# A change to a kernel

A Trainium2 kernel in raw Bass. Each change is traced through the code before it is run; then its result is given, and at the end why.

## The inputs

From the reference program:

~~~python
kernel_name = 'mk_flamingo_gated_d1_seqx_r8_191c3a'
~~~

The reference program's inputs, by name, type and shape:

~~~text
x: float32 [64, 128, 128]
ctx_1024: float32 [64, 77, 128]
g_xattn: float32 [1]
g_ffn: float32 [1]
L0_xattn_wq: float32 [128, 128]
L0_xattn_wk: float32 [128, 128]
L0_xattn_wv: float32 [128, 128]
L0_ffn_Wr: float32 [128, 8]
L0_ffn_br: float32 [8]
L0_ffn_W1: float32 [8, 128, 256]
L0_ffn_b1: float32 [8, 256]
L0_ffn_W2: float32 [8, 256, 128]
L0_ffn_b2: float32 [8, 128]
~~~

## The kernel

This version passes the check below. Parts that the changes do not touch are left out, as marked.

~~~python
from contextlib import ExitStack
import concourse.bass as bass
from concourse import mybir
ALU = mybir.AluOpType
ACT = mybir.ActivationFunctionType
AXIS_X = mybir.AxisListType.X
F32 = mybir.dt.float32
BF16 = mybir.dt.bfloat16
U32 = mybir.dt.uint32
I32 = mybir.dt.int32
EPS = 1e-5
CHUNKS = (8, 12, 12, 12, 12)
DENSE = 8
MAX_LAG = 8
SCORE_LAG = 13
OUT_LAG = 14
ROUTER_LAG = 20
def upper(ap):
    return ap.bitcast(BF16).rearrange("p (n t) -> p n t", t=2)[:, :, 1]
def clip(n, top):
    return max(0, min(n, top))
def flamingo_kernel(nc, x, ctx_t, g_xattn, g_ffn, w_att_t, w_router, b_router, w1, b1, w2, b2, out):
    B, S, D = x.shape
    NG, _, KEYS4 = ctx_t.shape
    NB = B // NG
    KEYS = KEYS4 // NB
    HEADS, DEPTH = 16, D // 16
    PER = 4
    HG = HEADS // PER
    ROWS = 128 // PER
    E = w_router.shape[1]
    HID = w1.shape[1] // E
    HC = HID // 128
    VW = DEPTH + 1
    WIDE = NB * S
    SCALE = 1.0 / float(DEPTH) ** 0.5
    assert S == 128 and D == 128 and NB == 4 and E == 8
    NC = len(CHUNKS)
    SEQ0 = [sum(CHUNKS[:c]) for c in range(NC)]
    QUADS = [(2 * n + 8) // 4 for n in CHUNKS]
    TILES = [4 * q for q in QUADS]
    QUAD0 = [sum(QUADS[:c]) for c in range(NC)]
    NQ = sum(QUADS)
    NMAX, TMAX = max(CHUNKS), max(TILES)
    SB, G0 = sum(CHUNKS), sum(CHUNKS) // NB
    assert SB + DENSE == B and all(n % NB == 0 for n in CHUNKS) and DENSE == 2 * NB
    CHUNK_OF = [c for c, n in enumerate(CHUNKS + (DENSE,)) for _ in range(n)]
    SEQ0.append(SB)
    CHUNK_OF_QUAD = [c for c in range(NC) for _ in range(QUADS[c])]
    LAST_ATT = B + OUT_LAG
    ROUTED = [SEQ0[c] + CHUNKS[c] - NB + ROUTER_LAG for c in range(NC)]
    RANKED = [t + 2 for t in ROUTED]
    PLACED = [t + 5 for t in ROUTED]
    SCATTER_AT, QUAD_AT, ADD_AT = [], [], []
    t = 0
    while len(ADD_AT) < SB:
        late = t >= LAST_ATT
        for _ in range(3 if late else 2):
            last = QUAD0[CHUNK_OF[len(ADD_AT)]] + QUADS[CHUNK_OF[len(ADD_AT)]] - 1 if len(ADD_AT) < SB else NQ
            if len(SCATTER_AT) < SB and PLACED[CHUNK_OF[len(SCATTER_AT)]] < t:
                SCATTER_AT.append(t)
            elif len(QUAD_AT) > last and QUAD_AT[last] + 3 <= t:
                ADD_AT.append(t)
        if len(QUAD_AT) < NQ and t not in RANKED:
            c = CHUNK_OF_QUAD[len(QUAD_AT)]
            whole = SEQ0[c] + CHUNKS[c]
            if len(SCATTER_AT) >= whole and SCATTER_AT[whole - 1] + (2 if late else 4) <= t:
                QUAD_AT.append(t)
        t += 1
    GATHERED = [ADD_AT[b // NB * NB + NB - 1] for b in range(SB)]
    SUM_AT = [GATHERED[b] + (2 if GATHERED[b] >= LAST_ATT else 4 + b % NB // 2) for b in range(SB)]
    assert SUM_AT == sorted(SUM_AT)
    GATED_ALL = B - NB + ROUTER_LAG
    DENSE_AT = []
    t = GATED_ALL + 1
    while len(DENSE_AT) < DENSE // NB * E:
        DENSE_AT.append(t)
        t += 2 if t < QUAD_AT[-1] else 1
    STORE_AT = [SUM_AT[NB * g + NB - 1] + 2 for g in range(G0)] + [DENSE_AT[E - 1] + 2, DENSE_AT[2 * E - 1] + 2]
    SLOTS = max(STORE_AT) + 1
    with ExitStack() as stack:
        def sb(name, shape, dt=F32):
            return stack.enter_context(nc.sbuf_tensor(name, shape, dt))
        def sem(name):
            return stack.enter_context(nc.semaphore(name))
# ... lines 86 to 170 left out
        q_dram = [nc.dram_tensor(f"q_dram{i}", [128, 4, WIDE], BF16).ap() for i in range(2)]
        k_dram = [nc.dram_tensor(f"k_dram{i}", [ROWS, 4, HG, KEYS4], BF16).ap() for i in range(2)]
        nm_dram = [nc.dram_tensor(f"nm_dram{i}", [128 // 2, S], BF16).ap() for i in range(2)]
        xs_dram = [nc.dram_tensor(f"xs_dram{i}", [TMAX * 128, 2 * D], BF16).ap() for i in range(2)]
        ys_dram = [nc.dram_tensor(f"ys_dram{i}", [TMAX * 128, D], F32).ap() for i in range(2)]
        flat = "p a b -> p (a b)"
        b2_rows, b2_rest = (back[k][:].rearrange(flat)[0:96, 0:E * D] for k in range(2))
        def bank(name):
            return stack.enter_context(nc.psum_tensor(name, [128, 512], F32))
# ... lines 180 to 187 left out
        def per(name, n):
            return [sem(f"{name}{i}") for i in range(n)]
# ... lines 190 to 218 left out
        s_rt, s_gexp, s_place = sem("routing_step"), sem("gap_exp_made"), sem("places_of_experts_made")
        s_relu, s_ys, s_half, s_sum = sem("hidden_made"), sem("ys_made"), sem("first_output_added"), sem("second_output_added")
        p_k, p_xT1, p_q, p_v, p_nm = (sem("pe_" + n) for n in ("k", "xT1", "q", "v", "max_turned"))
        p_max, p_st, p_pv, p_oT = (sem("pe_" + n) for n in ("max_scores", "scores", "values", "o_turned"))
        p_xT2, p_rt, p_rank, p_hid, p_y = (sem("pe_" + n) for n in ("xT2", "router", "ranks", "hidden", "y"))
        CHOSEN, BOTH, GATED, ROUTE = 12, 14, 18, 33
        FILLS = 12
        SIZES = CHUNKS + (DENSE,)
        def active(s):
            return 0 <= s < B
        def group_on(g):
            return 0 <= g < NG
        def place_of(b):
            c = CHUNK_OF[b]
            return c, b - SEQ0[c]
        def quads_at(s):
            return [q for q in range(NQ) if QUAD_AT[q] == s]
        def quads_before(s):
            return len([q for q in range(NQ) if QUAD_AT[q] < s])
        def ranks_before(s):
            return len([c for c in range(NC) if RANKED[c] < s])
        def max_to(b, h):
            return (max_bank, score_bank[0], score_bank[1], y_bank)[h] if b < NB else max_bank
        def dense_before(s):
            return len([n for n in range(len(DENSE_AT)) if DENSE_AT[n] < s])
        def two_banks(q):
            return QUAD_AT[q] >= GATED_ALL
        def dense_at(s):
            return [n for n in range(len(DENSE_AT)) if DENSE_AT[n] == s]
        def slots(slot):
            for t in range(SLOTS):
                slot(t)
        block = stack.enter_context(nc.Block())
        @block.sync
        def _(sp):
            x_g = x.rearrange("(g i) s d -> g s i d", i=NB)
            out_g = out.rearrange("(g i) s d -> g s i d", i=NB)
            def load_x(g):
                sp.dma_start(xs_all[:, NB * g:NB * (g + 1), :], x_g[g]).then_inc(s_x[g], 16)
            def load_ctx(g):
                if g >= 2:
                    sp.wait_ge(p_v, g - 1)
                sp.dma_start(ctx_in[g % 2][:], ctx_t[g]).then_inc(s_ctx[g % 2], 16)
            def store_k(g):
                sp.wait_ge(s_klo, g + 1)
                if g >= 2:
                    sp.wait_ge(s_kst[(g - 2) % 3], 16 * PER * ((g - 2) // 3 + 1))
                for t, half in ((0, 0), (2, 0), (1, 1)):
                    sp.dma_start(k_dram[g % 2][:, t, :, :].rearrange("p h n -> h p n"), k_hl[g % 2][:, half, :]
                                 ).then_inc(s_kw[g % 2], 16)
# ... lines 269 to 282 left out
            def store_q(g):
                sp.wait_ge(s_qlo, g + 1)
                if g >= 2:
                    sp.wait_ge(s_qst[(g - 2) % 3], 16 * ((g - 2) // 3 + 1))
                sp.dma_start(q_dram[g % 2][:, 0:2, :], q_hl[g % 2][:, 0:1, :].to_broadcast(
                    [128, 2, WIDE])).then_inc(s_qw[g % 2], 16)
                sp.dma_start(q_dram[g % 2][:, 2, :], q_hl[g % 2][:, 1, :]).then_inc(s_qw[g % 2], 16)
            def stack_q(g):
                sp.wait_ge(s_qw[g % 2], 32 * (g // 2 + 1))
                if g >= 3:
                    sp.wait_ge(p_st, HG * NB * (g - 2))
                sp.dma_start(q_st[g % 3][:], q_dram[g % 2].rearrange("(h p) t n -> (p t) h n", h=HG)
                             ).then_inc(s_qst[g % 3], 16)
            def store_max(g, half):
                sp.wait_ge(s_nmT, 2 * g + half + 1)
                sp.dma_start(nm_dram[half], nmT[:]).then_inc(s_nw[half], 16)
            def stack_max(g, half):
                sp.wait_ge(s_nw[half], 16 * (g + 1))
                sp.dma_start(q_st[g % 3][3::16, :, half * 2 * S:(half + 1) * 2 * S],
                             nm_dram[half].rearrange("(a h i) q -> a h (i q)", a=2 * PER, h=HG)).then_inc(s_nst[half][g % 3], 16)
            def load_tiles(q):
                c = CHUNK_OF_QUAD[q]
                sp.wait_ge(s_scat[c], 32 * CHUNKS[c])
                if q >= 3:
                    sp.wait_ge(p_hid, 2 * (q - 2))
                first = 512 * (q - QUAD0[c])
                for h in range(2):
                    sp.dma_start(xsT[q % 3][:, h, :], xs_dram[c % 2][first:first + 512, h * D:(h + 1) * D],
                                 transpose=True).then_inc(s_xs[q % 3], 16)
            def store_out(g):
                if g < G0:
                    sp.wait_ge(s_sum, NB * (g + 1))
                else:
                    sp.wait_ge(s_dsum, NB * E * (g - G0 + 1))
                sp.dma_start(out_g[g], xs_all[:, NB * g:NB * (g + 1), :]).then_inc(s_out, 16)
            def slot(t):
                u, r = t // NB, t % NB
                if r == 0 and group_on(u - 3):
                    store_max(u - 3, 1)
                if r == 0 and group_on(u - 1):
                    store_k(u - 1)
                if r == 1 and group_on(u - 3):
                    stack_max(u - 3, 1)
                if r == 1 and group_on(u - 1):
                    stack_k(u - 1)
                if r == 2 and group_on(u - 2):
                    store_max(u - 2, 0)
                if r == 2 and group_on(u - 1):
                    store_q(u - 1)
                if r == 2 and group_on(u + 2):
                    load_x(u + 2)
                if r == 2 and u >= 2 and group_on(u):
                    load_ctx(u)
                if r == 3 and group_on(u - 2):
                    stack_max(u - 2, 0)
                if r == 3 and group_on(u - 1):
                    stack_q(u - 1)
                for g in range(NG):
                    if t == STORE_AT[g]:
                        store_out(g)
                for q in quads_at(t + 1):
                    load_tiles(q)
            load_x(0)
# ... lines 346 to 352 left out
        def _(pe):
            mm = nc.tensor.matmul
            def seq_cut(b, width):
                return slice((b % NB) * width, (b % NB + 1) * width)
            def project_k(g):
                pe.wait_ge(s_ctx[g % 2], 16 * (g // 2 + 1))
                if g >= 4:
                    pe.wait_ge(s_xT2, clip(g - 3, NG))
                elif g >= 1:
                    pe.wait_ge(s_v, g)
                mm(group_bank[:, 0:KEYS4], wk_sb, ctx_in[g % 2][:], start=True, stop=True).then_inc(p_k, 1)
            def turn_x1(g):
                pe.wait_ge(s_klo, g + 1)
                pe.wait_ge(s_xn1, NB * (g + 1))
                for i in range(NB):
                    last = nc.tensor.transpose(group_bank[:, i * S:(i + 1) * S], xn1[:, i, :], ident[:])
                last.then_inc(p_xT1, 1)
            def project_q(g):
                pe.wait_ge(s_xT1, g + 1)
                mm(group_bank[:], wq_sb, xT1[:], start=True, stop=True).then_inc(p_q, 1)
            def project_v(g):
                pe.wait_ge(s_qlo, g + 1)
                for i in range(NB):
                    last = mm(group_bank[0:KEYS, i * D:(i + 1) * D], ctx_in[g % 2][:, i * KEYS:(i + 1) * KEYS], wv_sb,
                              start=True, stop=True, skip_group_check=True)
                last.then_inc(p_v, 1)
            def turn_x2(g):
                pe.wait_ge(s_v, clip(g + 4, NG))
                if g + 4 > NG:
                    pe.wait_ge(s_xT2, g)
                pe.wait_ge(s_xn2, NB * (g + 1))
                for i in range(NB):
                    last = nc.tensor.transpose(group_bank[:, i * S:(i + 1) * S], xn2[:, i, :], ident[:])
                last.then_inc(p_xT2, 1)
            def max_scores(b, h):
                g = b // NB
                if b % NB == 0 and h == 0:
                    pe.wait_ge(s_qst[g % 3], 16 * (g // 3 + 1))
                    pe.wait_ge(s_kst[g % 3], 16 * PER * (g // 3 + 1))
                n = HG * b + h + 1 - (HG if b < NB else 1)
                if n > 0:
                    pe.wait_ge(s_max, n)
                if h == 2 and b % NB == 0 and g >= 3:
                    pe.wait_ge(s_logit, g - 2)
                mm(max_to(b, h)[:, 0:PER * KEYS], q_st[g % 3][:, h, seq_cut(b, S)],
                   k_st[g % 3][:, h, b % NB, :, :].rearrange("p j k -> p (j k)"), start=True, stop=True,
                   skip_group_check=True).then_inc(p_max, 1)
            def turn_max(g, half):
                pe.wait_ge(s_nm, 2 * (2 * g + half + 1))
                b = NB * (g + 2) + 2 * half + 1 - OUT_LAG
                if active(b):
                    pe.wait_ge(s_onorm, b + 1)
                nc.tensor.transpose(o_bank[:].bitcast(BF16)[0:64, 0:S], nm_hl[:].rearrange("p j t c -> p (j t c)"),
                                    ident_b[:]).then_inc(p_nm, 1)
            def scores(b, h):
                g = b // NB
                if b % NB == 0 and h == 0:
                    pe.wait_ge(s_nst[0][g % 3], 16 * (g // 3 + 1))
                if b % NB == 2 and h == 0:
                    pe.wait_ge(s_nst[1][g % 3], 16 * (g // 3 + 1))
                if HG * b + h >= 2:
                    pe.wait_ge(s_exp, HG * b + h - 1)
                for j in range(PER):
                    last = mm(score_bank[h % 2][0:KEYS, j * S:(j + 1) * S], k_st[g % 3][:, h, b % NB, j, :],
                              q_st[g % 3][:, h, seq_cut(b, S)], start=True, stop=True, skip_group_check=True)
                last.then_inc(p_st, 1)
            def values(b, h):
                g = b // NB
                if h == 0:
                    pe.wait_ge(s_v, g + 1)
                    if b:
                        pe.wait_ge(s_oT, b)
                    else:
                        pe.wait_ge(s_ozero, 1)
                pe.wait_ge(s_exp, HG * b + h + 1)
                for j in range(PER):
                    last = mm(oT_bank[ROWS * j:ROWS * j + VW, h * S:(h + 1) * S], v_cols[g % 3][:, b % NB, h * PER + j, :],
                              probs[h][:, j * S:(j + 1) * S], start=True, stop=True, skip_group_check=True)
                last.then_inc(p_pv, 1)
            def turn_o(b, t):
                pe.wait_ge(s_oT, b + 1)
                if t % NB == 0 and group_on(t // NB - 3):
                    pe.wait_ge(s_nmT, 2 * (t // NB - 2))
                if t % NB == 2 and group_on(t // NB - 2):
                    pe.wait_ge(s_nmT, 2 * (t // NB - 2) + 1)
                if b:
                    pe.wait_ge(s_onorm, b)
                for h in range(HG):
                    last = nc.tensor.transpose(o_bank[:, h * S:(h + 1) * S], oT[:, h * S:(h + 1) * S], ident[:])
                last.then_inc(p_oT, 1)
            def route(g, t):
                if g == 0:
                    pe.wait_ge(s_bias, 16 * 3)
                pe.wait_ge(s_max, clip(HG * (t - MAX_LAG) + 2, HG * B))
                if g:
                    pe.wait_ge(s_logit, g)
                pe.wait_ge(s_xT2, g + 1)
                for i in range(NB):
                    last = mm(max_bank[:, router_out][:, i * E:(i + 1) * E], xT2[:, i * S:(i + 1) * S], wr_sb[:],
                              start=True, stop=True, skip_group_check=True)
                last.then_inc(p_rt, 1)
            def ranks(c):
                n = CHUNKS[c]
                pe.wait_ge(s_rt, ROUTE * c + BOTH)
                if quads_before(RANKED[c]):
                    pe.wait_ge(s_ys, quads_before(RANKED[c]))
                o = y_bank[:, 0:(n + 1) * E]
                mm(o, before_b[:], both[:, 0:n + 1, :].rearrange("p n e -> p (n e)"), start=True, stop=False,
                   skip_group_check=True)
                for k in range(n):
                    last = mm(o[:, (k + 1) * E:], ones_sq[:], both[:, k:k + 1, :].to_broadcast([128, n - k, E]),
                              start=False, stop=(k == n - 1), skip_group_check=True)
                last.then_inc(p_rank, 1)
            held = {}
            def name_weights(q):
                c = CHUNK_OF_QUAD[q]
                at_tile = 4 * (q - QUAD0[c])
                if at_tile == 0:
                    pe.wait_ge(s_rt, ROUTE * (c + 1))
                _, held[q] = nc.values_load_multi_w_load_instructions(
                    tile_w[c % 2][0:1, at_tile:at_tile + 4], engines=[mybir.EngineType.PE], min_val=0,
                    max_val=(E - 1) * HID, skip_runtime_bounds_check_because="DVE clamps the expert's number to 0..7")
            def hidden_part(q, half):
                k = 2 * q + half
                if half == 0:
                    pe.wait_ge(s_xs[q % 3], 32 * (q // 3 + 1))
                if q == 0 and half == 0:
                    pe.wait_ge(s_wlo, 2)
                    pe.wait_ge(s_b2s, 5)
                if two_banks(q) and half:
                    pe.wait_ge(s_xT2, NG)
                    pe.wait_ge(s_relu, k - 1)
                elif two_banks(q) and two_banks(q - 1):
                    pe.wait_ge(s_relu, k - 1)
                elif k:
                    pe.wait_ge(s_relu, k)
                to = group_bank if two_banks(q) and half else hidden_bank
                w_hi, tiles = upper(w1_sb[:]), xsT[q % 3]
                for t in range(2 * half, 2 * half + 2):
                    w = held[q][t]
                    cut = slice(t * 128, (t + 1) * 128)
                    for m in range(HC):
                        o = to[:, ((t % 2) * HC + m) * 128:((t % 2) * HC + m + 1) * 128]
                        at_w = bass.ds(w + m * 128, 128)
                        mm(o, w_hi[:, at_w], tiles[:, 0, cut], start=True, stop=False, skip_group_check=True)
                        mm(o, w1_lo[:, at_w], tiles[:, 0, cut], start=False, stop=False, skip_group_check=True)
                        last = mm(o, w_hi[:, at_w], tiles[:, 1, cut], start=False, stop=True, skip_group_check=True)
                last.then_inc(p_hid, 1)
            def rows_out(q):
                pe.wait_ge(s_relu, 2 * q + 2)
                if q:
                    pe.wait_ge(s_ys, q)
                if ranks_before(QUAD_AT[q] + 1):
                    pe.wait_ge(s_place, ranks_before(QUAD_AT[q] + 1))
                for t in range(4):
                    w = held[q][t]
                    o = y_bank[:, t * 128:(t + 1) * 128]
                    mm(o, ones_b[:], b2_split[:, bass.ds(w, 128)], start=True, stop=False, skip_group_check=True)
                    for m in range(HC):
                        last = mm(o, hidden[:, (2 * q + t // 2) % 4, t % 2, m, :], w2_sb[:, bass.ds(w + m * 128, 128)],
                                  start=False, stop=(m == HC - 1), skip_group_check=True)
                last.then_inc(p_y, 1)
                del held[q]
            def dense_units(n):
                g, e = G0 + n // E, n % E
                if n == 0:
                    pe.wait_ge(s_exp, HG * B)
                if e == 0:
                    pe.wait_ge(s_dlo, n // E + 1)
                if n:
                    pe.wait_ge(s_drelu, HC * n)
                w_hi = upper(w1_sb[:])
                for m in range(HC):
                    cut = slice(e * HID + m * 128, e * HID + (m + 1) * 128)
                    mm(score_bank[m][:], w_hi[:, cut], dense_rows[g % 2][:, 0, :], start=True, stop=False,
                       skip_group_check=True)
                    mm(score_bank[m][:], w1_lo[:, cut], dense_rows[g % 2][:, 0, :], start=False, stop=False,
                       skip_group_check=True)
                    mm(score_bank[m][:], w_hi[:, cut], dense_rows[g % 2][:, 1, :], start=False, stop=True,
                       skip_group_check=True).then_inc(p_dhid, 1)
            def dense_out(n):
                e = n % E
                to = (oT_bank, o_bank)[n % 2]
                pe.wait_ge(s_drelu, HC * (n + 1))
                if n == 0:
                    pe.wait_ge(s_oT, B)
                if n == 1:
                    pe.wait_ge(s_onorm, B)
                    pe.wait_ge(s_nmT, 2 * NG)
                if n >= 2:
                    pe.wait_ge(s_dsum, NB * (n - 1))
                for i in range(NB):
                    o = to[:, i * D:(i + 1) * D]
                    mm(o, ones_b[:], b2_split[:, e * HID:e * HID + D], start=True, stop=False, skip_group_check=True)
                    for m in range(HC):
                        last = mm(o, dense_hidden[n % 2][:, m, i * S:(i + 1) * S],
                                  w2_sb[:, (e * HC + m) * D:(e * HC + m + 1) * D], start=False, stop=(m == HC - 1),
                                  skip_group_check=True)
                last.then_inc(p_dy, 1)
            def slot(t):
                u, r = t // NB, t % NB
                mx, sc, ob = t - MAX_LAG, t - SCORE_LAG, t - OUT_LAG
                for q in quads_at(t):
                    name_weights(q)
                if r == 0 and group_on(u - 3):
                    turn_max(u - 3, 1)
                if r == 2 and group_on(u - 2):
                    turn_max(u - 2, 0)
                if active(sc):
                    scores(sc, 0)
                if active(mx):
                    max_scores(mx, 0)
                if r == 0 and group_on(u - 1):
                    project_k(u - 1)
                if r == 2 and group_on(u - 1):
                    project_q(u - 1)
                for n in dense_at(t):
                    dense_units(n)
                for q in quads_at(t):
                    hidden_part(q, 0)
                if active(sc):
                    scores(sc, 1)
                if active(mx):
                    max_scores(mx, 1)
                if active(ob):
                    turn_o(ob, t)
                if r == 0 and group_on(u - 5):
                    route(u - 5, t)
                for q in quads_at(t - 1):
                    rows_out(q)
                if active(sc):
                    values(sc, 0)
                    scores(sc, 2)
                if active(mx):
                    max_scores(mx, 2)
                if r == 1 and group_on(u - 1):
                    turn_x1(u - 1)
                if r == 3 and group_on(u - 1):
                    project_v(u - 1)
                if active(sc):
                    values(sc, 1)
                    scores(sc, 3)
                if active(mx):
                    max_scores(mx, 3)
                if active(sc):
                    values(sc, 2)
                for n in dense_at(t - 1):
                    dense_out(n)
                for q in quads_at(t):
                    hidden_part(q, 1)
                if r == 3 and group_on(u - 4):
                    turn_x2(u - 4)
                for c in range(NC):
                    if t == RANKED[c]:
                        ranks(c)
                if active(sc):
                    values(sc, 3)
            pe.wait_ge(s_wa, 16)
            pe.wait_ge(s_ident, 2)
            slots(slot)
        @block.scalar
        def _(act):
            copy = nc.scalar.copy
            def clear_k(i):
                copy(k_st[i][:].rearrange("p h i j k -> p (h i) (j k)"), zeros_b[:, None, 0:KEYS4].to_broadcast(
                    [128, HG * NB, KEYS4])).then_inc(s_kzero, 1)
            def turned_max(g, half):
                k = 2 * g + half
                act.wait_ge(p_nm, k + 1)
                if k:
                    act.wait_ge(s_nw[(k - 1) % 2], 16 * ((k - 1) // 2 + 1))
                copy(nmT[:], o_bank[:].bitcast(BF16)[0:64, 0:S]).then_inc(s_nmT, 1)
            def output_rows(b):
                act.wait_ge(p_pv, HG * (b + 1))
                if b:
                    act.wait_ge(p_oT, b)
                copy(oT[:], oT_bank[:]).then_inc(s_oT, 1)
            def exp_scores(b, h):
                act.wait_ge(p_st, HG * b + h + 1)
                if b:
                    act.wait_ge(p_pv, HG * (b - 1) + h + 1)
                nc.scalar.activation(probs[h][:], score_bank[h % 2][0:KEYS, :], ACT.Exp, scale=SCALE).then_inc(s_exp, 1)
            def k_high(g):
                act.wait_ge(p_k, g + 1)
                if g >= 2:
                    act.wait_ge(s_kw[g % 2], 48 * (g // 2))
                copy(k_hl[g % 2][:, 0, :], group_bank[:, 0:KEYS4]).then_inc(s_khi, 1)
            def q_high(g):
                act.wait_ge(p_q, g + 1)
                if g >= 2:
                    act.wait_ge(s_qw[g % 2], 32 * (g // 2))
                copy(q_hl[g % 2][:, 0, :], group_bank[:]).then_inc(s_qhi, 1)
            def turned_x1(g):
                act.wait_ge(p_xT1, g + 1)
                if g:
                    act.wait_ge(p_q, g)
                copy(xT1[:], group_bank[:]).then_inc(s_xT1, 1)
            def v_columns(g):
                act.wait_ge(p_v, g + 1)
                if g == 0:
                    act.wait_ge(s_fill, FILLS)
                if g >= 3:
                    act.wait_ge(p_pv, HG * NB * (g - 2))
                copy(v_cols[g % 3][:, :, :, 0:DEPTH], group_bank[0:KEYS, :].rearrange(
                    "p (i h d) -> p i h d", i=NB, h=HEADS)).then_inc(s_v, 1)
            def turned_x2(g):
                act.wait_ge(p_xT2, g + 1)
                if g:
                    act.wait_ge(p_rt, g)
                copy(xT2[:], group_bank[:]).then_inc(s_xT2, 1)
            def rows_high(g):
                c, i = place_of(NB * g)
                act.wait_ge(s_xn2, NB * (g + 1))
                if i == 0 and c < 2:
                    act.wait_ge(s_b2s, 5)
                if i == 0 and c >= 2:
                    act.wait_ge(s_scat[c - 2], 32 * CHUNKS[c - 2])
                copy(rows[c % 2][:, i:i + NB, 0:D], xn2[:]).then_inc(s_rhi, 1)
            held = {}
            def name_biases(q):
                c = CHUNK_OF_QUAD[q]
                at_tile = 4 * (q - QUAD0[c])
                if at_tile == 0:
                    act.wait_ge(s_rt, ROUTE * (c + 1))
                if q == 0:
                    act.wait_ge(s_b1c, 16)
                _, held[q] = nc.values_load_multi_w_load_instructions(
                    tile_b[c % 2][0:1, at_tile:at_tile + 4], engines=[mybir.EngineType.Activation], min_val=0,
                    max_val=(E - 1) * HC, skip_runtime_bounds_check_because="DVE clamps the expert's number to 0..7")
            def relu(q, half):
                k = 2 * q + half
                act.wait_ge(p_hid, k + 1)
                if q >= 2:
                    act.wait_ge(p_y, q - 1)
                of = group_bank if two_banks(q) and half else hidden_bank
                for i in range(2):
                    for m in range(HC):
                        j = i * HC + m
                        last = nc.scalar.activation(
                            hidden[:, k % 4, i, m, :], of[:, j * 128:(j + 1) * 128], ACT.Relu,
                            bias=b1_cols[:, bass.ds(held[q][2 * half + i] + m, 1)])
                last.then_inc(s_relu, 1)
            def outputs(q):
                act.wait_ge(p_y, q + 1)
                if q >= 2:
                    act.wait_ge(s_yst[q % 2], 16 * (q // 2))
                copy(ys[q % 2][:].rearrange("p t d -> p (t d)"), y_bank[:]).then_inc(s_ys, 1)
# ... lines 700 to 708 left out
            def gap_exponent(c):
                n = SIZES[c]
                act.wait_ge(s_rt, ROUTE * c + CHOSEN)
                nc.scalar.activation(gap_exp[:, 0:n], gap[:, 0:n], ACT.Exp).then_inc(s_gexp, 1)
            def b2_part(k):
                halves = b2_split[:].rearrange("p (e t d) -> p e t d", e=E, t=2)[:, :, 0, :]
                r = slice(32 * k, 32 * k + 1)
                part = (upper(b2_rows[r, :]), upper(b2_rest[r, :]), b2_rows[r, :])[k]
                act.wait_ge(s_fill, FILLS)
                act.wait_ge(s_b2s, 2)
                copy(halves[r], part.rearrange("p (e d) -> p e d", e=E)).then_inc(s_b2s, 1)
            def dense_rows_high(g):
                act.wait_ge(s_xT2, g + 1)
                act.wait_ge(s_qw[g % 2], 32 * (NG // 2))
                copy(dense_rows[g % 2][:, 0, :], xT2[:]).then_inc(s_dhi, 1)
# ... lines 724 to 733 left out
            def slot(t):
# ... lines 735 to 758 left out
                if r == 2 and group_on(u - 2):
                    turned_max(u - 2, 0)
                if active(ob):
                    output_rows(ob)
                for q in quads_at(t - 2):
                    store_y(q)
                for n in dense_at(t):
                    dense_relu(n)
                if active(sc):
                    exp_scores(sc, 0)
                if r == 0 and group_on(u - 1):
                    k_high(u - 1)
                if r == 2 and group_on(u - 1):
                    q_high(u - 1)
                for q in quads_at(t):
                    name_biases(q)
                    relu(q, 0)
                if active(sc):
                    exp_scores(sc, 1)
                for q in quads_at(t - 1):
                    outputs(q)
                if active(sc):
                    exp_scores(sc, 2)
                if r == 1 and group_on(u - 1):
                    turned_x1(u - 1)
                if r == 3 and group_on(u - 1):
                    v_columns(u - 1)
                if active(sc):
                    exp_scores(sc, 3)
                for q in quads_at(t):
                    relu(q, 1)
                if r == 3 and group_on(u - 4):
# ... lines 791 to 819 left out
        def _(dve):
            V = nc.vector
            def stats1_of(b):
                dve.wait_ge(s_x[b // NB], 16)
                if b:
                    dve.wait_ge(s_mv1, b)
                V.bn_stats(stats1[:], xs_all[:, b, :]).then_inc(s_bn1, 1)
            def mean_var1(b):
                g, i = b // NB, b % NB
                dve.wait_ge(s_bn1, b + 1)
                if i == 0 and g >= 2:
                    dve.wait_ge(s_xn1, NB * (g - 1))
                V.bn_aggr(mv1[g % 2][:, i, :], stats1[:]).then_inc(s_mv1, 1)
            def var_eps1(g):
                dve.wait_ge(s_mv1, NB * (g + 1))
                if g >= 2:
                    dve.wait_ge(s_rstd1, g - 1)
                V.tensor_scalar_add(ve1[g % 2][:], mv1[g % 2][:, :, 1], EPS).then_inc(s_ve1, 1)
            def normed1(g):
                dve.wait_ge(s_rstd1, g + 1)
                if g:
                    dve.wait_ge(p_xT1, g)
                for i in range(NB):
                    V.tensor_scalar(xn1[:, i, :], xs_all[:, NB * g + i, :], mv1[g % 2][:, i, 0:1],
                                    rstd1[g % 2][:, i:i + 1], ALU.subtract, ALU.mult).then_inc(s_xn1, 1)
            def stats2_of(b):
                dve.wait_ge(s_x1, b + 1)
                if b:
                    dve.wait_ge(s_mv2, b)
                V.bn_stats(stats2[:], xs_all[:, b, :]).then_inc(s_bn2, 1)
            def mean_var2(b):
                g, i = b // NB, b % NB
                dve.wait_ge(s_bn2, b + 1)
                if i == 0 and g >= 2:
                    dve.wait_ge(s_xn2, NB * (g - 1))
                V.bn_aggr(mv2[g % 2][:, i, :], stats2[:]).then_inc(s_mv2, 1)
            def var_eps2(g):
                dve.wait_ge(s_mv2, NB * (g + 1))
                if g >= 2:
                    dve.wait_ge(s_rstd2, g - 1)
                V.tensor_scalar_add(ve2[g % 2][:], mv2[g % 2][:, :, 1], EPS).then_inc(s_ve2, 1)
            def normed2(g):
                dve.wait_ge(s_rstd2, g + 1)
                if g:
                    dve.wait_ge(p_xT2, g)
                    dve.wait_ge(s_rlo, clip(g, G0))
                for i in range(NB):
                    V.tensor_scalar(xn2[:, i, :], xs_all[:, NB * g + i, :], mv2[g % 2][:, i, 0:1],
                                    rstd2[g % 2][:, i:i + 1], ALU.subtract, ALU.mult).then_inc(s_xn2, 1)
            def rows_low(g):
                c, i = place_of(NB * g)
                dve.wait_ge(s_rhi, g + 1)
                V.tensor_tensor(rows[c % 2][:, i:i + NB, D:2 * D], xn2[:], rows[c % 2][:, i:i + NB, 0:D],
                                ALU.subtract).then_inc(s_rlo, 1)
            def k_low(g):
                dve.wait_ge(s_khi, g + 1)
                V.tensor_tensor(k_hl[g % 2][:, 1, :], group_bank[:, 0:KEYS4], k_hl[g % 2][:, 0, :],
                                ALU.subtract).then_inc(s_klo, 1)
            def q_low(g):
                dve.wait_ge(s_qhi, g + 1)
                V.tensor_tensor(q_hl[g % 2][:, 1, :], group_bank[:], q_hl[g % 2][:, 0, :],
                                ALU.subtract).then_inc(s_qlo, 1)
            def head_max(b, h):
                g, i = b // NB, b % NB
                dve.wait_ge(p_max, HG * b + h + 1)
                if i % 2 == 0 and h == 0 and g:
                    dve.wait_ge(s_nm, 2 * (2 * g - 1 + i // 2))
                V.tensor_reduce(neg_max[:, i // 2, :, h, i % 2], max_to(b, h)[:, 0:PER * KEYS].rearrange(
                    "p (j k) -> p j k", j=PER), AXIS_X, ALU.max, negate=True).then_inc(s_max, 1)
# ... lines 889 to 908 left out
            def add_attention(b):
                if b == 0:
                    dve.wait_ge(s_tanh, 1)
                dve.wait_ge(s_xn1, NB * (b // NB + 1))
                dve.wait_ge(s_onorm, b + 1)
                V.scalar_tensor_tensor(out=xs_all[:, b, :], in0=o_norm[:].rearrange("p h d -> p (h d)"),
                                       scalar=tanh_g[:, 0:1], in1=xs_all[:, b, :], op0=ALU.mult,
                                       op1=ALU.add).then_inc(s_x1, 1)
            def make_logits(g):
                c, i = place_of(NB * g)
                dve.wait_ge(p_rt, g + 1)
                if i == 0 and c:
                    dve.wait_ge(s_rt, ROUTE * (c - 1) + 6)
                V.tensor_tensor(logits[:, i:i + NB, :], max_bank[:, router_out].rearrange("p (i e) -> p i e", i=NB),
                                br_sb[:, None, :].to_broadcast([128, NB, E]), ALU.add).then_inc(s_logit, 1)
# ... lines 924 to 950 left out
            def choose_both(c):
                n, r = CHUNKS[c], ROUTE * c + CHOSEN
                if c:
                    dve.wait_ge(p_rank, c)
                V.memset(both[:, n, :], 0.0).then_inc(s_rt, 1)
                dve.wait_ge(s_rt, r + 1)
                V.tensor_tensor(both[:, 0:n, :], chosen[0][:, 0:n, :], chosen[1][:, 0:n, :], ALU.add).then_inc(s_rt, 1)
# ... lines 958 to 970 left out
            def gates_of_all():
                first, second = (gate[k][NC % 4][:, 0:DENSE].unsqueeze(2).to_broadcast([128, DENSE, E]) for k in range(2))
                dve.wait_ge(s_rt, ROUTE * NC + CHOSEN + 4)
                V.tensor_tensor(placed[0][:, 0:DENSE, :], chosen[0][:, 0:DENSE, :], first, ALU.mult).then_inc(s_gall, 1)
                V.tensor_tensor(placed[1][:, 0:DENSE, :], chosen[1][:, 0:DENSE, :], second, ALU.mult).then_inc(s_gall, 1)
                dve.wait_ge(s_gall, 2)
                V.tensor_tensor(gate_all[:], placed[0][:, 0:DENSE, :], placed[1][:, 0:DENSE, :], ALU.add).then_inc(s_gall, 1)
            def dense_rows_low(g):
                dve.wait_ge(s_dhi, g - G0 + 1)
                V.tensor_tensor(dense_rows[g % 2][:, 1, :], xT2[:], dense_rows[g % 2][:, 0, :],
                                ALU.subtract).then_inc(s_dlo, 1)
            def dense_add(n):
                g, e = G0 + n // E, n % E
                y = (oT_bank, o_bank)[n % 2]
                dve.wait_ge(p_dy, n + 1)
                if n == 0:
                    dve.wait_ge(s_gall, 3)
                if e == 0:
                    dve.wait_ge(s_xn2, NB * (g + 1))
                else:
                    dve.wait_ge(s_dsum, NB * n)
                for i in range(NB):
                    to = xs_all[:, NB * g + i, :]
                    V.scalar_tensor_tensor(out=to, in0=y[:, i * D:(i + 1) * D],
                                           scalar=gate_all[:, NB * g + i - SB, e:e + 1], in1=to, op0=ALU.mult,
                                           op1=ALU.add).then_inc(s_dsum, 1)
            def count_tiles(c):
                n, r = CHUNKS[c], ROUTE * c + GATED
                ranks = y_bank[:, 0:(n + 1) * E].rearrange("p (n e) -> p n e", e=E)
                dve.wait_ge(p_rank, c + 1)
                dve.wait_ge(s_rt, r)
                V.tensor_tensor(more_rows[:, :, 0:n], ranks[:, n, :].unsqueeze(2).to_broadcast([128, E, n]),
                                tile_rows[:, None, 0:n].to_broadcast([128, E, n]), ALU.is_gt).then_inc(s_rt, 1)
                dve.wait_ge(s_rt, r + 1)
                V.tensor_reduce(n_tiles[:], more_rows[:, :, 0:n], AXIS_X, ALU.add).then_inc(s_rt, 1)
                dve.wait_ge(s_rt, r + 2)
                V.tensor_tensor(tile_end_parts[:], upto[:], n_tiles[:, None, :].to_broadcast([128, E, E]),
                                ALU.mult).then_inc(s_rt, 1)
                dve.wait_ge(s_rt, r + 3)
                V.tensor_reduce(tile_end[:], tile_end_parts[:], AXIS_X, ALU.add).then_inc(s_rt, 1)
                dve.wait_ge(s_rt, r + 4)
                V.tensor_tensor(row0[:], tile_end[:], n_tiles[:], ALU.subtract).then_inc(s_rt, 1)
                dve.wait_ge(s_rt, r + 5)
                V.scalar_tensor_tensor(out=place[:, 0:n, :], in0=row0[:, None, :].to_broadcast([128, n, E]),
                                       scalar=128.0, in1=ranks[:, 0:n, :], op0=ALU.mult,
                                       op1=ALU.add).then_inc(s_place, 1)
            def find_places(c, k):
                n, r = CHUNKS[c], ROUTE * c + GATED + 5 + 3 * k
                if k == 0:
                    dve.wait_ge(s_place, c + 1)
                V.tensor_tensor(placed[k][:, 0:n, :], chosen[k][:, 0:n, :], place[:, 0:n, :], ALU.mult).then_inc(s_rt, 1)
                dve.wait_ge(s_rt, r + 1)
                V.tensor_reduce(at_f[k][:, 0:n], placed[k][:, 0:n, :], AXIS_X, ALU.add).then_inc(s_rt, 1)
                dve.wait_ge(s_rt, r + 2)
                if c >= 4:
                    for g in range(SEQ0[c - 4] // NB, SEQ0[c - 3] // NB):
                        dve.wait_ge(s_back[g], 16 * 2 * NB)
                V.tensor_copy(at[k][c % 4][:, 0:n], at_f[k][:, 0:n]).then_inc(s_rt, 1)
            def name_experts(c):
                T, r = TILES[c], ROUTE * c + GATED + 11
                V.tensor_tensor(past[:, 0:T, :], tile_no[:, 0:T].unsqueeze(2).to_broadcast([128, T, E]),
                                tile_end[:, None, :].to_broadcast([128, T, E]), ALU.is_ge).then_inc(s_rt, 1)
                dve.wait_ge(s_rt, r + 1)
                V.tensor_reduce(past_sum[:, 0:T], past[:, 0:T, :], AXIS_X, ALU.add).then_inc(s_rt, 1)
                dve.wait_ge(s_rt, r + 2)
                if c >= 2:
                    dve.wait_ge(p_hid, 2 * QUAD0[c - 1])
                if c >= 2:
                    dve.wait_ge(s_relu, 2 * QUAD0[c - 1])
                V.tensor_scalar(tile_b[c % 2][:, 0:T], past_sum[:, 0:T], E - 1.0, float(HC), ALU.min,
                                ALU.mult).then_inc(s_rt, 1)
                V.tensor_scalar(tile_w[c % 2][:, 0:T], past_sum[:, 0:T], E - 1.0, float(HID), ALU.min,
                                ALU.mult).then_inc(s_rt, 1)
            def add_experts(b):
                g = b // NB
                c, i = place_of(b)
                to = xs_all[:, b, :]
                dve.wait_ge(s_back[g], 16 * 2 * NB)
                dve.wait_ge(s_rt, ROUTE * c + GATED)
                V.scalar_tensor_tensor(out=to, in0=back[0][:, b % 16, :], scalar=gate[0][c % 4][:, i:i + 1], in1=to,
                                       op0=ALU.mult, op1=ALU.add).then_inc(s_half, 1)
                dve.wait_ge(s_half, b + 1)
                V.scalar_tensor_tensor(out=to, in0=back[1][:, b % 16, :], scalar=gate[1][c % 4][:, i:i + 1], in1=to,
                                       op0=ALU.mult, op1=ALU.add).then_inc(s_sum, 1)
            def split_experts(part):
                half = slice(part * (E * HID // 2), (part + 1) * (E * HID // 2))
                dve.wait_ge(s_w, 16 * 8)
                V.tensor_tensor(w1_lo[:, half], w1_sb[:, half], upper(w1_sb[:])[:, half],
                                ALU.subtract).then_inc(s_wlo, 1)
            def routing_step(c, step):
                if step == 0:
                    choose(c, 0)
                if step == 1:
                    choose(c, 1)
                    choose_both(c)
                if step == 2:
                    make_gates(c)
                if step == 3:
                    count_tiles(c)
                if step == 4:
                    find_places(c, 0)
                    find_places(c, 1)
                if step == 5:
                    name_experts(c)
            def slot(t):
                u, r = t // NB, t % NB
                mx, ob = t - MAX_LAG, t - OUT_LAG
                if r == 1 and group_on(u - 1):
                    normed1(u - 1)
                if r == 3 and group_on(u - 4):
                    normed2(u - 4)
                if active(mx):
                    head_max(mx, 0)
                if r == 0 and 0 <= u - 5 < G0:
                    rows_low(u - 5)
                if r == 0 and G0 <= u - 5 < NG:
                    dense_rows_low(u - 5)
                if active(t):
                    stats1_of(t)
                if active(mx):
                    head_max(mx, 1)
                if r == 0 and group_on(u - 1):
                    k_low(u - 1)
                if r == 2 and group_on(u - 1):
                    q_low(u - 1)
                if r == 0 and group_on(u - 5):
                    make_logits(u - 5)
                if active(ob):
                    heads_normed(ob)
                if active(mx):
                    head_max(mx, 2)
                if active(t):
                    mean_var1(t)
                if active(ob):
                    add_attention(ob)
                    stats2_of(ob)
                for b in range(SB):
                    if SUM_AT[b] == t:
                        add_experts(b)
                for n in dense_at(t - 1):
                    dense_add(n)
                if active(mx):
                    head_max(mx, 3)
                if active(ob):
                    mean_var2(ob)
                if r == 3 and group_on(u):
                    var_eps1(u)
                if r % 2 == 1 and group_on(u - 2):
                    max_halves(u - 2, r // 2)
                if r == 1 and group_on(u - 4):
                    var_eps2(u - 4)
                if t in (33, 34):
                    split_experts(t - 33)
                for c in range(NC):
                    if ROUTED[c] <= t <= PLACED[c]:
                        routing_step(c, t - ROUTED[c])
                if t == GATED_ALL:
                    choose(NC, 0)
                    choose(NC, 1)
                    make_gates(NC)
                    gates_of_all()
            V.memset(zeros_b[:], 0.0).then_inc(s_zeros, 1)
            V.memset(oT_bank[:], 0.0).then_inc(s_ozero, 1)
            slots(slot)
        @block.gpsimd
        def _(pool):
            G = nc.gpsimd
            def rstd1_of(g):
                pool.wait_ge(s_ve1, g + 1)
                if g >= 2:
                    pool.wait_ge(s_xn1, NB * (g - 1))
                G.tensor_tensor(rstd1[g % 2][:], ve1[g % 2][:], power[:], ALU.pow).then_inc(s_rstd1, 1)
            def rstd2_of(g):
                pool.wait_ge(s_ve2, g + 1)
                if g >= 2:
                    pool.wait_ge(s_xn2, NB * (g - 1))
                G.tensor_tensor(rstd2[g % 2][:], ve2[g % 2][:], power[:], ALU.pow).then_inc(s_rstd2, 1)
            def keep_pace(t, n, k):
                if t < LAST_ATT:
                    pool.wait_ge(p_st, clip(HG * (t - SCORE_LAG) + 2 * n + k, HG * B))
                elif k == 0:
                    if n == 0:
                        pool.wait_ge(p_hid, 2 * quads_before(t))
                    if n == 1:
                        pool.wait_ge(p_hid, 2 * quads_before(t) + len(quads_at(t)))
                    if n >= 2:
                        pool.wait_ge(p_y, quads_before(t))
                    if dense_before(t):
                        pool.wait_ge(p_dhid, HC * dense_before(t))
            def scatter(b, n):
                c, i = place_of(b)
                if i == 0:
                    if c < 2:
                        pool.wait_ge(s_clear[c], 16 * 8)
                    pool.wait_ge(s_rt, ROUTE * (c + 1))
                    pool.wait_ge(s_rlo, (SEQ0[c] + CHUNKS[c]) // NB)
                    if c >= 2:
                        for q in range(QUAD0[c - 1] - 3, QUAD0[c - 1]):
                            pool.wait_ge(s_xs[q % 3], 32 * (q // 3 + 1))
                for k in range(2):
                    keep_pace(SCATTER_AT[b], n, k)
                    G.indirect_dma_start(out=xs_dram[c % 2], out_offset=bass.IndirectOffsetOnAxis(
                        ap=at[k][c % 4][:, i:i + 1], axis=0), in_=rows[c % 2][:, i, :],
                        in_offset=None).then_inc(s_scat[c], 16)
            def gather(b, n):
                g = b // NB
                c, i = place_of(b)
                if i == 0:
                    last = QUAD0[c] + QUADS[c] - 1
                    for q in (last - 1, last):
                        pool.wait_ge(s_yst[q % 2], 16 * (q // 2 + 1))
                if b % NB == 0 and g >= 4:
                    pool.wait_ge(s_sum, NB * (g - 3))
                for k in range(2):
                    keep_pace(ADD_AT[b], n, k)
                    G.indirect_dma_start(out=back[k][:, b % 16, :], out_offset=None,
                                         in_=ys_dram[c % 2][0:TILES[c] * 128, :],
                                         in_offset=bass.IndirectOffsetOnAxis(ap=at[k][c % 4][:, i:i + 1], axis=0)
                                         ).then_inc(s_back[g], 16)
            def split_bias(of, rest, done):
                pool.wait_ge(s_bias, 16 * 3)
                G.tensor_tensor(rest, of, upper(of), ALU.subtract).then_inc(done, 1)
                pool.wait_ge(done, 1)
                G.tensor_tensor(of[64:96], rest[64:96], upper(rest[64:96]), ALU.subtract).then_inc(done, 1)
                pool.wait_ge(done, 2)
            def slot(t):
                u, r = t // NB, t % NB
                if r == 0 and group_on(u - 1):
                    rstd1_of(u - 1)
                if r == 2 and group_on(u - 4):
                    rstd2_of(u - 4)
                if t == 14:
                    split_bias(b2_rows, b2_rest, s_b2s)
                n = 0
                for b in range(SB):
                    if SCATTER_AT[b] == t:
                        scatter(b, n)
                        n += 1
                for b in range(SB):
                    if ADD_AT[b] == t:
                        gather(b, n)
                        n += 1
            G.memset(ones_k[:], 1.0).then_inc(s_ones, 1)
            G.memset(k_st[0][:], 0.0).then_inc(s_kzero0, 1)
# ... lines 1215 to 1240 left out
def kernel(x, ctx_1024, g_xattn, g_ffn, L0_xattn_wq, L0_xattn_wk, L0_xattn_wv, L0_ffn_Wr, L0_ffn_br,
# ... lines 1242 to 1247 left out
    B, K, D = ctx.shape
    E, _, H = np.asarray(L0_ffn_W1).shape
# ... lines 1250 to 1263 left out
    aps = [nc.dram_tensor(k, v.shape, mybir.dt.from_np(v.dtype), kind="ExternalInput").ap()
           for k, v in arrays.items()]
    out = nc.dram_tensor("out", x.shape, F32, kind="ExternalOutput").ap()
# ... lines 1267 to 1270 left out
~~~

## The check

Each version is built for the chip and then run in the instruction-level simulator with its race detector on. The run must end, and the outputs must be finite and agree with the reference within bounds. A version can fail by a data race, a semaphore race, a deadlock, NaN or inf, wrong values, a read of memory that it has not written, or a refusal by the build. The simulator fills memory that was never written with NaN and refuses most reads of bytes that still belong to an earlier tile.

## Change 1, to the kernel above

~~~diff
--- before.py
+++ after.py
@@ -498,21 +498,22 @@
                         mm(o, w1_lo[:, at_w], tiles[:, 0, cut], start=False, stop=False, skip_group_check=True)
                         last = mm(o, w_hi[:, at_w], tiles[:, 1, cut], start=False, stop=True, skip_group_check=True)
                 last.then_inc(p_hid, 1)
-            def rows_out(q):
-                pe.wait_ge(s_relu, 2 * q + 2)
-                if q:
+            def rows_out(q, half):
+                pe.wait_ge(s_relu, 2 * q + half + 1)
+                if half == 0 and q:
                     pe.wait_ge(s_ys, q)
-                if ranks_before(QUAD_AT[q] + 1):
+                if half == 0 and ranks_before(QUAD_AT[q] + 1):
                     pe.wait_ge(s_place, ranks_before(QUAD_AT[q] + 1))
-                for t in range(4):
+                for t in range(2 * half, 2 * half + 2):
                     w = held[q][t]
                     o = y_bank[:, t * 128:(t + 1) * 128]
                     mm(o, ones_b[:], b2_split[:, bass.ds(w, 128)], start=True, stop=False, skip_group_check=True)
                     for m in range(HC):
                         last = mm(o, hidden[:, (2 * q + t // 2) % 4, t % 2, m, :], w2_sb[:, bass.ds(w + m * 128, 128)],
                                   start=False, stop=(m == HC - 1), skip_group_check=True)
-                last.then_inc(p_y, 1)
-                del held[q]
+                if half:
+                    last.then_inc(p_y, 1)
+                    del held[q]
             def dense_units(n):
                 g, e = G0 + n // E, n % E
                 if n == 0:
@@ -579,12 +580,14 @@
                 if r == 0 and group_on(u - 5):
                     route(u - 5, t)
                 for q in quads_at(t - 1):
-                    rows_out(q)
+                    rows_out(q, 0)
                 if active(sc):
                     values(sc, 0)
                     scores(sc, 2)
                 if active(mx):
                     max_scores(mx, 2)
+                for q in quads_at(t - 1):
+                    rows_out(q, 1)
                 if r == 1 and group_on(u - 1):
                     turn_x1(u - 1)
                 if r == 3 and group_on(u - 1):
@@ -1075,12 +1078,11 @@
             def slot(t):
                 u, r = t // NB, t % NB
                 mx, ob = t - MAX_LAG, t - OUT_LAG
+                sums = [b for b in range(SB) if SUM_AT[b] == t]
+                if active(mx):
+                    head_max(mx, 0)
                 if r == 1 and group_on(u - 1):
                     normed1(u - 1)
-                if r == 3 and group_on(u - 4):
-                    normed2(u - 4)
-                if active(mx):
-                    head_max(mx, 0)
                 if r == 0 and 0 <= u - 5 < G0:
                     rows_low(u - 5)
                 if r == 0 and G0 <= u - 5 < NG:
@@ -1089,6 +1091,8 @@
                     stats1_of(t)
                 if active(mx):
                     head_max(mx, 1)
+                if r == 3 and group_on(u - 4):
+                    normed2(u - 4)
                 if r == 0 and group_on(u - 1):
                     k_low(u - 1)
                 if r == 2 and group_on(u - 1):
@@ -1104,13 +1108,14 @@
                 if active(ob):
                     add_attention(ob)
                     stats2_of(ob)
-                for b in range(SB):
-                    if SUM_AT[b] == t:
-                        add_experts(b)
+                for b in sums[0::2]:
+                    add_experts(b)
                 for n in dense_at(t - 1):
                     dense_add(n)
                 if active(mx):
                     head_max(mx, 3)
+                for b in sums[1::2]:
+                    add_experts(b)
                 if active(ob):
                     mean_var2(ob)
                 if r == 3 and group_on(u):
~~~

### Trace

1. The diff by hunk.
 - PE `rows_out(q, half)`: now two calls. It touches `y_bank`, `hidden`, and the waits on `s_relu`, `s_ys`, `s_place`; `p_y` and `del held[q]` happen only at half 1.
 - PE `slot`: half 0 stays before `values(sc, 0)`, and half 1 moves after `max_scores(mx, 2)`.
 - DVE `slot`: `head_max(mx, 0)` now precedes `normed1`. `normed2` moves after `head_max(mx, 1)`.
 - DVE `slot`: `sums` lists the sequences of the slot. `sums[0::2]` runs before `dense_add`, and `sums[1::2]` after `head_max(mx, 3)`. This touches `xs_all`, `back`, `s_half`, `s_sum`.

2. `rows_out`, data. Half 0 waits `s_relu >= 2q+1` and reads `hidden[:, (2q)%4]`; half 1 waits 2q+2 and reads `(2q+1)%4`. For q=0 the values are 1 and 2; for q=5, 11 and 12; for q=37, 75 and 76. `relu(q, half)` adds one at the end of its activations, so each half reads finished data. Reuse of a `hidden` slot waits `p_y >= q-1`, which still arrives after half 1 of q-2, and the skill's tensor page says matmuls complete in program order. That closes the overwrite.

3. `rows_out`, bank. Could anything use `y_bank` between the halves? Only `scores` (score banks), `values` (`oT_bank`) and `max_scores(mx, 2)` run there. `max_to` names `y_bank` only for h=3 and b<4, in slots 8 to 11, before any quad. `outputs(q)` waits `p_y >= q+1`, so ACT reads only after half 1. Each tile's `start=True` clears bits over the bank, not data (the skill's PSUM page), and earlier tiles of that bank are already complete sums. No fault here.

4. Does the later half 1 close a cycle? ACT waits in `outputs(q)` after `exp_scores(sc, 1)`. PE must first pass `values(sc, 0)` and `scores(sc, 2)`, which need `s_exp >= HG*sc+1`, made by `exp_scores(sc, 0)` ahead of `outputs`. `max_scores(mx, 2)` needs `head_max(mx, 1)`, and at group starts `make_logits`; its DVE predecessors `k_low` and `q_low` need `k_high` and `q_high`, both ahead of `outputs` on ACT. `rows_low` needs `rows_high`, whose call is in left-out lines. The printed part shows no cycle.

5. The moved norms. `normed1` (r=1) now follows `head_max(mx, 0)`, which needs `max_scores(mx, 0)`; PE reaches that before `turn_x1`, the consumer of `s_xn1`. `normed2` (r=3) needs `s_rstd2`, `p_xT2`, `s_rlo` from earlier slots, and `turn_x2` waits for it after `max_scores(mx, 3)`, which needs `head_max(mx, 2)`, still later than `normed2` on DVE. `mean_var2` still follows it in the slot. These reorderings hold.

6. `add_experts`: how many sequences share a slot? `SUM_AT` adds `4 + b % NB // 2` before `LAST_ATT`, which puts two in a slot, but a flat 2 from `LAST_ATT` on, which puts all four members of a group in one slot, since `GATHERED` is equal across the group. B = 56 + 8 = 64, so `LAST_ATT` = 78.

7. The schedule by hand. `ROUTED` = 24, 36, 48, 60, 72; `RANKED` = 26, 38, 50, 62, 74; `PLACED` = 29, 41, 53, 65, 77; `QUADS` = 6, 8, 8, 8, 8.
 - Chunk 0: scatters 30–33, quads 37, 39–43, gathers 46–49. Sums pair up in slots 51–54.
 - Chunk 1: scatters 42–47, quads 51–58, gathers from 61. Sequences 8 to 17 go in 61–65; in 66–71 chunk 3's scatters take both places, so 18 and 19 are at 72. Group 16–19 sums at 76 and 77.
 - Chunk 2: scatters 54–59, quads 63–70, gathers from 73. 20–23 finish at 74 (sums 78, 79), 24–27 at 76 (sums 80, 81), and 28, 29 are at 77.
 - From 78 on, chunk 4's twelve scatters take three places a slot, 78–81. Sequences 30 and 31 are gathered at 82. `GATHERED` of 28–31 is 82 >= 78, so `SUM_AT` is 84 for all four.

8. Early slots with the new order: `sums = [16, 17]` at 76 gives 16, then 17. `s_half` goes to 17, and the wait is 17; then 18, wait 18. Ascending order holds wherever there are two.

9. Slot 84: `sums = [28, 29, 30, 31]`. `sums[0::2]` is 28, 30, and `sums[1::2]` is 29, 31. Is order harmless? `dve.wait_ge(s_half, b + 1)` counts all sequences up to b.
 - Before: 28 sequences done, `s_half` = 28.
 - b=28: the first op makes 29, wait 29 passes, `s_sum` = 29.
 - b=30: the first op makes 30, then `wait_ge(s_half, 31)`. The missing increment belongs to b=29, whose instruction lies later in the same DVE stream. The only printed incrementer of `s_half` is `add_experts` on DVE.
 DVE never leaves this wait.

10. Is DVE able to arrive there? The waits on `s_back[7]` come from Pool gathers at slot 82, which depend on earlier quads and on `p_hid`, `p_y` and `p_dhid` counts of earlier work; nothing changed blocks them. `s_rt` for chunk 2 was met long before. Groups 8 to 13, gathered later, have the same four-in-a-slot form.

11. Weighing. The split `rows_out` and the moved norms come out sound on printed lines. The interleaving of `sums` meets a group of four at slot 84, where DVE waits for `s_half` 31 with only 30 reachable. This is independent of timing, and no data fault is found before it. Afterwards `s_sum` never reaches 32, so `store_out(7)` and later work stall too. The forecast is a deadlock.

Verdict before the run: it deadlocks (chance of passing: 3 in 100).

### Result

The version deadlocked.

~~~text
DeadlockException: Deadlock detected!
simulate(): machine quiescent with 6 timeline(s) still parked — deadlock:
  Core 0: DVE waits for an instruction of its own.
  Core 0: DVE is stuck at I-19094 (TensorScalarPtr, kernel.py:1056): first_output_added (Sem223) is 30 and must be >= 31. DVE I-19103 (TensorScalarPtr, kernel.py:1053) would add 1, but comes 7 instructions after this wait, on the same engine; 25 more instructions would add to it.
  Core 0: PL is stuck at I-20224 (EventSemaphore, just before kernel.py:1191): pe_hidden (Sem237) is 68 and must be >= 69. PE I-11224 (Matmult, kernel.py:499) would add 1, but comes 20 instructions after I-11168, where PE is stuck; 7 more instructions would add to it.
  Core 0: SP is stuck at I-659 (DMACopy, kernel.py:317): second_output_added (Sem224) is 29 and must be >= 32. DVE I-19094 (TensorScalarPtr, kernel.py:1056) would add 1, but DVE is stuck at it; 26 more instructions would add to it.
  Core 0: PE is stuck at I-11168 (EventSemaphore, just before kernel.py:497): tiles_loaded1 (Sem159) is 352 and must be >= 384. SP I-662 (DmaTransposeAnt, kernel.py:310) would add 16, but comes 2 instructions after I-659, where SP is stuck; 3 more instructions would add to it.
  Core 0: ACT is stuck at I-15870 (EventSemaphore, just before kernel.py:694): pe_hidden (Sem237) is 68 and must be >= 69. PE I-11224 (Matmult, kernel.py:499) would add 1, but comes 20 instructions after I-11168, where PE is stuck; 7 more instructions would add to it.
~~~

## Trying a fix

Step 9 found this fault. DVE holds `first_output_added` (`s_half`) at 30 and needs 31, in `add_experts(30)`; I-19103, seven instructions later, is the first op of `add_experts(29)`. The repair keeps `sums` ascending over both places, so it cuts the list in two contiguous parts.

~~~diff
--- before.py
+++ after.py
@@ -1109,5 +1109,5 @@
                     add_attention(ob)
                     stats2_of(ob)
-                for b in sums[0::2]:
+                for b in sums[:(len(sums) + 1) // 2]:
                     add_experts(b)
                 for n in dense_at(t - 1):
@@ -1115,5 +1115,5 @@
                 if active(mx):
                     head_max(mx, 3)
-                for b in sums[1::2]:
+                for b in sums[(len(sums) + 1) // 2:]:
                     add_experts(b)
                 if active(ob):
~~~

Slot 84 now adds 28 and 29, then 30 and 31, so each `s_half` wait counts only earlier instructions. Slots with one or two sequences keep their order. The remaining risk is a cycle through `dense_add`, which precedes the second part: PE in slot 84 needs tiles that SP loads behind stores of sums from slot 81 or before, so none appears. Later slots with the split `rows_out` have not been run, a small remaining doubt. Chance of passing: 94 in 100.

The patched version passed the check.

The run confirms that contiguous parts let DVE pass slot 84 and finish in the simulator, which is a cure; the patched version was not run on a chip. No order beyond ascending sequences is added. In a slot of four sequences, two are still added in the place before `dense_add` and two in the place after it, so nothing of the change is given up but the alternation. No `head_max` runs in those slots, since `mx` is past the last sequence. The split `rows_out` and the moved norms passed only together, so neither is proven alone.

## Why change 1 failed

The deciding rule comes from the code and the message: a wait cannot be met by a later increment of its own queue. Before the change, the ascending loop over `b` protected the wait in `add_experts`, whatever number of sequences shared a slot. The Trainium skill's PSUM page calls the VectorE queue strict FIFO, so a chip would hang too (not run).

The trace in hindsight. Step 9 decided it, with step 7 supplying the slot.

Step 7 has two false figures. "gathers 46–49" should be 48 to 51, because chunk 1's scatters take both places in slots 42 to 47. "Sums pair up in slots 51–54" should be 53 to 56. Neither touches the later chunks; recounted, sequences 30 and 31 are gathered at 82 and the group sums at 84.

Step 10 names only slot 82 for the gathers behind `s_back[7]`; by step 7's own count, sequences 28 and 29 are gathered at 77, and slot 82 only completes the count. The result shows that DVE reached the sums of sequence 30, which settles step 10's question. The cycle check in step 4 left the `rows_high` call open; the patched version passed with the split `rows_out` and the moved norms, so no deadlock lay there in the simulator.

To carry over. When a loop whose waits count all earlier trips is cut into interleaved parts, run the cut on the longest list a slot can hold. Two members kept the order here and four broke it.
